# A change to a kernel

A Trainium2 kernel in raw Bass. Each change is traced through the code before it is run; then its result is given, and at the end why.

## The inputs

From the reference program:

~~~python
kernel_name = 'mk_vit_tower_cls_d1_tok_img2048_r4_435e9f'
~~~

The reference program's inputs, by name, type and shape:

~~~text
x: float32 [8, 256, 64, 2]
cls_tok: float32 [1, 1, 512]
L0_tok_log_dt: float32 [256]
L0_tok_B_ri: float32 [256, 64, 2]
L0_tok_inv_A_real: float32 [256, 64]
L0_tok_A_imag: float32 [256, 64]
L0_attn_Wq: float32 [512, 512]
L0_attn_bq: float32 [512]
L0_attn_Wk: float32 [512, 512]
L0_attn_bk: float32 [512]
L0_attn_Wv: float32 [512, 512]
L0_attn_bv: float32 [512]
L0_attn_Wo: float32 [512, 512]
L0_attn_bo: float32 [512]
L0_attn_spiral_weight: float32 [16]
L0_attn_helix_rotation: float32 [512]
L0_ffn_router_w: float32 [512, 8]
L0_ffn_router_b: float32 [8]
L0_ffn_expert_w: float32 [8, 512, 512]
L0_ffn_expert_b: float32 [8, 512]
L0_ffn_out_w: float32 [512, 512]
L0_ffn_out_b: float32 [512]
~~~

## The kernel

This version passes the check below. Parts that the changes do not touch are left out, as marked.

~~~python
from contextlib import ExitStack
import concourse.bass as bass
from concourse import mybir
F32 = mybir.dt.float32
F32R = mybir.dt.float32r
ALU = mybir.AluOpType
ACT = mybir.ActivationFunctionType
AX_X = mybir.AxisListType.X
P = 128
BANK = 512
EPS = 1e-5
TWO_PI_HI = 6.28125
# ... lines 13 to 15 left out
def vit_tower_kernel(nc, x, cls_tok, log_dt, B_ri, inv_A_real, A_imag, Wq, bq, Wk, bk, Wv, bv, Wo, bo,
                     spiral, rot, router_w, router_b, expert_w, expert_b, out_w, out_b, out):
    NB, NH_SSM, NS, _ = x.shape
    D = Wq.shape[0]
    NHEAD = spiral.shape[0]
    DH = D // NHEAD
    NE = router_w.shape[1]
    KC = D // P
    HPC = P // DH
    HALVES = NH_SSM // P
# ... lines 26 to 29 left out
    NA = 8
    NBP = D // NA
    NLOW = NBP // 4
    NZ = 7
    PIECE = 8
    PIECES = (NBP - NLOW) // PIECE + NB
    LOW_TURNS = NLOW // 4
    TURNS = LOW_TURNS + 2 * PIECES
    TILES = NB * HALVES
    CLS = TILES
    HB = 16
    GROUP = NB // 2
    CHUNKS = HALVES * 2 * 2
    SEL = 2
# ... lines 44 to 53 left out
    FIRST_BANKS = (0, 1, 2, 3, 6, 7, 4, 5)
    UNITS = KC * HALVES
    assert S2 == P and NBP * NA == D and NB * NA == 64 and HALVES == 2 and DH == 32
    with ExitStack() as whole:
        def sb(scope, name, shape, dt=F32):
            return scope.enter_context(nc.sbuf_tensor(name, shape, dt))
        def sem(name):
            return whole.enter_context(nc.semaphore(name))
        ps = whole.enter_context(nc.psum_tensor("ps", [P, 8, BANK], F32))
# ... lines 63 to 75 left out
        with ExitStack() as in_startup:
# ... lines 77 to 80 left out
            mask = sb(in_startup, "mask", [P, KC, P])
        tok = sb(whole, "tok", [P, TILES + 1, D])
# ... lines 83 to 89 left out
        before = sb(whole, "before", [P, P])
# ... lines 91 to 107 left out
        wq_raw, wqT_hi, wqT_lo = turned_matrix("wq")
        wk_raw, wkT_hi, wkT_lo = turned_matrix("wk")
        wv_raw, wvT_hi, wvT_lo = turned_matrix("wv")
        wo_raw, woT_hi, woT_lo = turned_matrix("wo")
# ... lines 112 to 115 left out
        bv_col = sb(attn, "bv_col", [P, KC])
        xc_hi = sb(attn, "xc_hi", [P, KC, 2], F32R)
        xc_lo = sb(attn, "xc_lo", [P, KC, 2], F32R)
        u_sb = sb(attn, "u_sb", [P, D])
# ... lines 120 to 139 left out
        rT = sb(mk, "rT", [P, P, NBP])
        with ExitStack() as early:
            rcol = sb(early, "rcol", [P, 2, KC])
# ... lines 143 to 147 left out
            vc_hi = sb(early, "vc_hi", [P, KC, 2], F32R)
            vc_lo = sb(early, "vc_lo", [P, KC, 2])
            bvc_hi = sb(early, "bvc_hi", [P, KC], F32R)
            bvc_neg = sb(early, "bvc_neg", [P, KC])
            vblk_hi = sb(early, "vblk_hi", [P, KC, P], F32R)
            vblk_lo = sb(early, "vblk_lo", [P, KC, P], F32R)
            bo_row = sb(early, "bo_row", [1, D])
            e16 = sb(early, "e16", [1, P])
        lT = sb(mk, "lT", [P, P, NB * NA])
        so = sb(mk, "so", [P, 2, HB * NBP])
# ... lines 158 to 166 left out
        at = attn
# ... lines 168 to 239 left out
        signals = {
# ... lines 241 to 317 left out
            "dve_onehot": "the slots' tiles times the tokens' tiles, then two pieces of the slots' places, one-hot",
# ... lines 319 to 323 left out
            "dve_bias_added": "an expert's bias added",
# ... lines 325 to 330 left out
            "pe_cls_x": "the class row's column, then it less its high part",
            "pe_table_turned": "a bank of turned tables",
            "pe_tokens": "token values of four channels, half of their rows",
            "pe_x_turned": "a turned tile",
            "pe_qk": "q or k of a chunk",
            "pe_cls_value": "the class value, then it less its high part",
            "pe_u": "the class value and biases through Wo",
# ... lines 338 to 344 left out
            "pe_projected": "a tile through Wo",
            "pe_cls_projected": "the class rows through Wo",
# ... lines 347 to 353 left out
            "pe_comb_turned": "a turned combined tile",
            "pe_out": "a tile through the output matrix",
# ... lines 356 to 362 stand in the diff
            "loaded_wo": "Wo",
            "loaded_bo": "bo",
            "loaded_cls": "the class token",
            "loaded_cls_row": "the class token, for its norm",
            "loaded_tokens0": "the first batch's tokens",
            "loaded_near": "the tokens of the rest of the first channels",
            "loaded_far": "the tokens of the other channels",
            "loaded_router": "the router",
            "loaded_out_bias": "the output bias",
            "loaded_biases": "the experts' biases",
# ... lines 373 to 379 left out
        st_h = [sem(f"stored_h{i}") for i in range(2)]
        got_x = [sem(f"got_x{i}") for i in range(2)]
        st_y = [sem(f"st_y{i}") for i in range(2)]
# ... lines 383 to 392 stand in the diff
            step(0, 0, True)
            step(1, 1, True)
            with engine.Fori(1, LOOPED) as pair:
# ... lines 396 to 401 left out
        def _(sp):
            whole.enter_context(nc.allow_non_contiguous_dma(reason="a few hundred words of parameters"))
            sp.dma_start(cls_in[0:NB, :], cls_tok[0, :, :].broadcast_to([NB, D])).then_inc(s["loaded_cls_row"], 16)
            sp.dma_start(ldt[:, :], log_dt.rearrange("(f p) -> p f", p=P)).then_inc(s["loaded_ssm"], 16)
# ... lines 406 to 421 stand in the diff
            sp.dma_start(x_in[:, :, :, :], x[:, 0:P].rearrange("c p n r -> p c n r")).then_inc(s["loaded_x0"], 16)
            sp.wait_ge(s["pool_u_zeroed"], 1)
            for k in range(SEL):
                sp.dma_start(y_slots[(SLOTS + k) * P:(SLOTS + k + 1) * P, :], u_sb[:, :]).then_inc(st_h[k], 16)
            sp.dma_start(rb[:, :], router_b.rearrange("(a n) -> a n", a=1).broadcast_to([P, NE])
                         ).then_inc(s["loaded_router"], 16)
            sp.wait_ge(s["pool_routing_const"], 1)
# ... lines 429 to 457 stand in the diff
                         ).then_inc(s["loaded_out_bias"], 16)
            sp.wait_ge(s["pool_cls_zeroed"], 1)
            sp.dma_start(tok[0:NB, CLS, :], cls_tok[0, :, :].broadcast_to([NB, D])).then_inc(s["loaded_cls"], 16)
# ... lines 461 to 463 left out
            def keep_h(m, st):
                sp.wait_ge(s["pool_out_bias"], 2 * m + st + 1)
                sp.dma_start(h_dram[st * NB + m], h_ob[:, st, :]).then_inc(st_h[st], 16)
            def keep_xn(m, st):
                sp.wait_ge(s["dve_xn"], 2 * m + st + 1)
                t = st * NB + m
                sp.dma_start(xn_dram[t * P:(t + 1) * P, :], tok[:, t, :]).then_inc(s["stored_xn"], 16)
# ... lines 471 to 494 left out
            sp.dma_start(h_dram[CLS], h_ob[:, 0, :]).then_inc(st_h[0], 16)
            sp.wait_ge(s["dve_xn"], NT)
            sp.dma_start(xn_dram[CLS * P:, :], tok[:, CLS, :]).then_inc(s["stored_xn"], 16)
            sp.wait_ge(s["pe_logits"], NT)
            sp.wait_ge(st_h[0], 16 * (NB + 2))
            sp.wait_ge(st_h[1], 16 * (NB + 1))
# ... lines 501 to 519 left out
        def _(pool):
            pool.memset(u_sb[:, :], 0.0).then_inc(s["pool_u_zeroed"], 1)
# ... lines 522 to 532 left out
            pool.iota(tile_of[:, :], pattern=[[1, NT], [0, SEL]], base=0, channel_multiplier=0,
# ... lines 534 to 536 left out
            pool.iota(spare[:, :], pattern=[[P, SEL]], base=SLOTS * P + 1, channel_multiplier=1,
# ... lines 538 to 543 left out
            pool.affine_select(out=spare[:, :], in_=spare[:, :], compare_op=ALU.is_ge, fill=0.0, base=-NB,
                               pattern=[[0, SEL]], channel_multiplier=1).then_inc(s["pool_routing_const"], 1)
# ... lines 546 to 552 left out
            pool.memset(mask[:, :, :], 1.0).then_inc(s["pool_filled"], 1)
            pool.memset(e16[:, :], 0.0).then_inc(s["pool_filled"], 1)
            pool.wait_ge(s["pool_filled"], 2)
            pool.affine_select(out=mask[:, :, :], in_=mask[:, :, :], compare_op=ALU.is_ge, fill=0.0, base=0,
                               pattern=[[P, KC], [-DH, P]], channel_multiplier=1).then_inc(s["pool_filled"], 1)
            pool.memset(e16[:, NHEAD:NHEAD + 1], 1.0).then_inc(s["pool_e_row"], 1)
# ... lines 559 to 561 left out
            pool.affine_select(out=mask[:, :, :], in_=mask[:, :, :], compare_op=ALU.is_ge, fill=0.0, base=DH - 1,
                               pattern=[[-P, KC], [DH, P]], channel_multiplier=-1).then_inc(s["pool_head_mask"], 1)
            n_angle = [0]
            def link(ins):
# ... lines 566 to 572 stand in the diff
            link(pool.tensor_scalar(turns[:, :, :], turns[:, :, :], ROUND_MAGIC, None, ALU.add))
            link(pool.tensor_scalar(turns[:, :, :], turns[:, :, :], ROUND_MAGIC, None, ALU.subtract))
            link(pool.tensor_scalar(angle_part[:, :, :], turns[:, :, :], -TWO_PI_HI, None, ALU.mult))
            link(pool.tensor_tensor(angle[:, :, :], bc(rcol[:, 0:1, :], both), angle_part[:, :, :], ALU.add))
# ... lines 577 to 580 left out
                               ).then_inc(s["pool_angles"], 1)
            pool.wait_ge(s["act_sines"], 1)
# ... lines 583 to 588 stand in the diff
                pool.wait_ge(s["dve_ln_step"], n * 5 + 5)
                pool.tensor_tensor(lnr[:, 1, :], lnr[:, 0, :], mhalf[:, :], ALU.pow).then_inc(s["pool_step"], 1)
            pool.wait_ge(s["pool_constants"], 1)
# ... lines 592 to 598 stand in the diff
            pool.wait_ge(s["pool_filled"], 6)
            for t, n in ((pclsT, BODY), (pccT, P)):
                pool.affine_select(out=t[:, :], in_=t[:, :], compare_op=ALU.not_equal, fill=1.0, base=-NHEAD,
                                   pattern=[[0, n]], channel_multiplier=1).then_inc(s["pool_constants"], 1)
            pool.memset(prb[:, :, :, BODY:KPAD], 0.0).then_inc(s["pool_constants"], 1)
            def keep_cls(c, u):
                pool.wait_ge(s["dve_normed"], c * UNITS + u + 1)
                column = prb[:, u % 2, :, BODY]
                dst = pcls_early[:, u, :] if u < 3 else pcls[:, u % 2, u // 2 * HPC:(u // 2 + 1) * HPC]
                pool.tensor_tensor(dst, column, ones[:, 0, :], ALU.mult).then_inc(s["pool_key_col"], 1)
            def move_early(c, first):
# ... lines 610 to 612 left out
                pool.tensor_tensor(pcls[:, :, 0:HPC], pcls_early[:, 0:2, :], ones[:, :, :], ALU.mult)
                pool.tensor_tensor(pcls[:, 0, HPC:2 * HPC], pcls_early[:, 2, :], ones[:, 0, :], ALU.mult
                                   ).then_inc(s["pool_key_moved"], 1)
            def cls_cols(c, gr):
                if gr == 0:
                    pool.wait_ge(s["dve_cls_pT"], c + 1)
                column = ptc[:, :, gr * HPC:(gr + 1) * HPC].rearrange("p t h -> p h t")
                pool.tensor_tensor(pts[:, gr * HPC:(gr + 1) * HPC, :, BODY], column, ones[:, :, :].rearrange("p t h -> p h t"), ALU.mult
                                   ).then_inc(s["pool_cls_cols"], 1)
            def body(c, first, last):
                for u in range(UNITS):
# ... lines 624 to 631 left out
                    if u in (4, 5) and not first:
                        pool.wait_ge(s["dve_residual"], 2 * (c - 1) + u - 3)
                        pool.wait_ge(st_h[u - 4], 16 * c)
# ... lines 635 to 639 left out
            def add_bias(m, st):
                pool.tensor_tensor(h_ob[:, st, :], tok[:, st * NB + m, :], ob[:, :], ALU.add).then_inc(s["pool_out_bias"], 1)
# ... lines 642 to 645 left out
            pool.memset(tok[:, CLS, :], 0.0).then_inc(s["pool_cls_zeroed"], 1)
# ... lines 647 to 652 left out
            for st in range(HALVES):
                pool.wait_ge(s["dve_residual"], 2 * last + st + 1)
                pool.wait_ge(st_h[st], 16 * NB)
# ... lines 656 to 659 left out
            pool.wait_ge(st_h[0], 16 * (NB + 1))
            pool.tensor_tensor(h_ob[:, 0, :], tok[:, CLS, :], ob[:, :], ALU.add).then_inc(s["pool_out_bias"], 1)
# ... lines 662 to 677 left out
            for done in st_y:
                pool.wait_ge(done, 16 * SLOTS // 2)
            for t in range(NT):
                if t >= 2:
                    pool.wait_ge(s["dve_combined"], 2 * (t - 1))
                for k in range(SEL):
                    pool.indirect_dma_start(
                        out=rows[:, 2 * (t % 2) + k, :], out_offset=None, in_=y_slots,
                        in_offset=bass.IndirectOffsetOnAxis(ap=slot_of[:, SEL * t + k:SEL * t + k + 1], axis=0)
                        ).then_inc(got_y[t % 2], 16)
        @block.scalar
        def _(act):
            act.wait_ge(s["loaded_ssm"], 64)
            act.activation(prm[:, 0, :, :], iar[:, :, :], ACT.Exp).then_inc(s["act_exp_params"], 1)
            act.activation(dt2[:, 0, :], ldt[:, :], ACT.Exp).then_inc(s["act_exp_params"], 1)
# ... lines 693 to 700 stand in the diff
                    act.activation(dst[:, ic, :], ps[:, 4 + ic, :], ACT.Copy).then_inc(s["act_w_high"], 1)
            def w_low(n, dst):
                for ic in range(KC):
                    act.wait_ge(s["pe_w_rest"], n * KC + ic + 1)
                    act.activation(dst[:, ic, :], ps[:, 4 + ic, :], ACT.Copy).then_inc(s["act_w_low"], 1)
            def w_scale(raw, scale):
                for o in range(KC):
# ... lines 708 to 754 stand in the diff
                               ACT.Copy).then_inc(s["act_table_kept"], 1)
            def keep_pieces(hf, p0, p1):
                for p in range(p0, p1):
                    for k in range(2):
                        n = hf * TURNS + LOW_TURNS + 2 * p + k
                        if p < PIECES - NB:
                            turned(n, rT, NLOW + PIECE * p + 4 * k)
                        else:
                            turned(n, lT, (p - (PIECES - NB)) * NA + 4 * k)
            def keep_tokens(g):
# ... lines 765 to 781 stand in the diff
                turned(TURNS + q, rT, 4 * q)
            keep_pieces(1, 0, upper + GROUP)
            keep_tokens(2)
            keep_pieces(1, upper + GROUP, PIECES)
            keep_tokens(3)
            def hi_xT(n, bank, st):
                act.wait_ge(s["pe_x_turned"], n + 1)
                act.activation(xT_hi[:, :, st * P:st * P + P], ps[:, bank, :].rearrange("p (k t) -> p k t", k=KC),
                               ACT.Copy).then_inc(s["act_xT_high"], 1)
            act.activation(xT_hi[:, :, BODY:KPAD], xc_hi[:, :, :].bitcast(F32), ACT.Copy).then_inc(s["act_xT_high"], 1)
            hi_xT(0, 0, 0)
            hi_xT(1, 1, 1)
            def hi_qk(c, m, first=False):
                ci, bank = m // 2, FIRST_BANKS[m] if first else 7 - m % 2
                act.wait_ge(s["pe_qk"], c * 2 * KC + m + 1)
                dst, bias = (q_hi, q_bias) if m % 2 == 0 else (k_hi, k_bias)
                act.activation(dst[:, ci, :], ps[:, bank, 0:KPAD], ACT.Identity, bias=bias[:, ci:ci + 1]
                               ).then_inc(s["act_qk_high"], 1)
# ... lines 800 to 806 stand in the diff
                    if j % 2 == 0:
                        act.wait_ge(s["dve_max"], 2 * n + j // 2 + 1)
                    e = act.activation(prb[:, u % 2, j, 0:KEYS], ps[:, j, 0:KEYS], ACT.Exp,
                                       bias=negmax[:, u % 2, j:j + 1], accum_out=rowsum[:, u % 2, j:j + 1])
                e.then_inc(s["act_exp"], 1)
            def keep_pt(c, u, b):
                act.wait_ge(s["pe_p_turned"], 2 * (c * UNITS + u) + b + 1)
                ci, st = u // 2, u % 2
                slot = ci * HPC + 2 * b
                act.activation(pts[:, slot:slot + 2, :, st * P:(st + 1) * P],
                               ps[:, 4, :].rearrange("p (h t s) -> p h t s", h=2, t=HALVES),
                               ACT.Copy).then_inc(s["act_pT_kept"], 1)
            def keep_v(c, st):
                act.wait_ge(s["pe_values"], c * HALVES + st + 1)
                act.activation(v_sb[:, st, :], ps[:, 7, :], ACT.Copy).then_inc(s["act_v_kept"], 1)
            def hi_ot(c, gr):
                act.wait_ge(s["pe_pv"], c * KC + gr + 1)
                act.activation(oT_hi[:, gr, :], ps[:, 5, 0:BODY], ACT.Copy).then_inc(s["act_oT_high"], 1)
# ... lines 825 to 887 left out
            def hi_expert(e):
                act.wait_ge(ld_ew[e], 16)
                act.activation(ew_hi[:, e, :, :], ew[:, e, :, :], ACT.Copy).then_inc(s["act_expert_high"], 1)
            def hi_turned(bank, u, done):
                act.activation(xnT_hi[:, u, :, :], ps[:, bank, :].rearrange("p (k t) -> p k t", k=KC), ACT.Copy
                               ).then_inc(s[done], 1)
# ... lines 894 to 914 left out
            act.activation(of_tile[:, :, 1, :], hit[:, :, :], ACT.Copy, scale=part[:, 0:1]).then_inc(s["act_places"], 1)
# ... lines 916 to 918 left out
            act.activation(ow_hi[:, :, :], ow[:, :, :], ACT.Copy).then_inc(s["act_out_w_high"], 1)
# ... lines 920 to 960 left out
        def _(dve):
# ... lines 962 to 1055 left out
            for hf in range(HALVES):
# ... lines 1057 to 1062 left out
                for lv in range(1, 4):
# ... lines 1064 to 1068 left out
                    put(dve.tensor_tensor(tmp, bc(r_low[:, 0:n, 1:2, :], part_shape),
                                          bc(zt[:, lv, hf].unsqueeze(1), part_shape), ALU.mult))
# ... lines 1071 to 1077 left out
                for p in range(PIECES):
# ... lines 1079 to 1081 left out
                    if p < upper:
                        k, j = 4 + p // 2, PIECE * (p % 2)
                        first, second, done = r_low[:, j:j + PIECE, 0:1, :], r_low[:, j:j + PIECE, 1:2, :], "dve_r_upper"
                        by, by_t = bc(zs[:, k, hf].unsqueeze(1), shape), bc(zt[:, k, hf].unsqueeze(1), shape)
                    else:
                        if p == upper:
                            dve.wait_ge(s["loaded_x0" if hf == 0 else "loaded_x1"], 16)
                        if p == upper + 2:
                            dve.wait_ge(s["dve_r_upper"], (hf + 1) * upper)
                            dve.wait_ge(s["pe_table_turned"], hf * TURNS + LOW_TURNS)
                        c = p - upper
                        first, second = (x_in[:, c, :, i].unsqueeze(1).unsqueeze(1) for i in range(2))
                        by, by_t, done = w_pow[:, hf, 0], w_pow[:, hf, 1], "dve_l_product"
                    dve.tensor_tensor(to[:, 0], bc(first, shape), by, ALU.mult)
                    dve.tensor_tensor(to[:, 1], bc(second, shape), by_t, ALU.mult).then_inc(s[done], 1)
            def ln(n, tiles, rows):
                for i, t in enumerate(tiles):
                    dve.bn_stats(lnst[0:rows, i, :], tok[0:rows, t, :]).then_inc(s["dve_ln_step"], 1)
# ... lines 1100 to 1103 left out
                dve.tensor_scalar(lnr[0:rows, 0, :], lnmv[0:rows, :, 1], EPS, None, ALU.add).then_inc(s["dve_ln_step"], 1)
            def ln_apply(n, tiles, rows):
                dve.wait_ge(s["pool_step"], n + 1)
                for i, t in enumerate(tiles):
                    dve.tensor_scalar(xhat[0:rows, i, :], tok[0:rows, t, :], lnmv[0:rows, i, 0:1],
                                      lnr[0:rows, 1, i:i + 1], ALU.subtract, ALU.mult).then_inc(s["dve_xhat"], 1)
# ... lines 1110 to 1116 stand in the diff
            ln_apply(0, (0, NB), P)
            def lo_xT(n, bank, st):
# ... lines 1119 to 1123 left out
            def lo_qk(c, m, first=False):
                ci, bank = m // 2, FIRST_BANKS[m] if first else 7 - m % 2
                dve.wait_ge(s["act_qk_high"], c * 2 * KC + m + 1)
                dst, hi, bias = (q_lo, q_hi, q_bias) if m % 2 == 0 else (k_lo, k_hi, k_bias)
                dve.scalar_tensor_tensor(out=dst[:, ci, :], in0=ps[:, bank, 0:KPAD], scalar=bias[:, ci:ci + 1],
                                         in1=hi[:, ci, :].bitcast(F32), op0=ALU.add, op1=ALU.subtract
# ... lines 1130 to 1132 left out
            dve.wait_ge(s["pool_head_mask"], 1)
            dve.wait_ge(s["dve_qk_low"], 2 * KC)
            for ci in range(KC):
                dve.tensor_scalar(qblk_hi[:, ci, :], mask[:, ci, :], q_hi[:, ci, BODY:KEYS].bitcast(F32), None,
                                  ALU.mult).then_inc(s["dve_spread"], 1)
                dve.tensor_scalar(qblk_lo[:, ci, :], mask[:, ci, :], q_lo[:, ci, BODY:KEYS].bitcast(F32), None,
# ... lines 1139 to 1146 left out
            def norm(c, u):
# ... lines 1148 to 1151 left out
                for j in range(HPC):
# ... lines 1153 to 1159 left out
            def residual(c, st, bank):
                dve.wait_ge(s["pe_projected"], c * HALVES + st + 1)
                t = tok[:, st * NB + c, :]
                dve.tensor_tensor(t, ps[:, bank, :], t, ALU.add).then_inc(s["dve_residual"], 1)
            def residual_stats(m, st):
                dve.bn_stats(st2[:, st, :], tok[:, st * NB + m, :]).then_inc(s["dve_stats2"], 1)
# ... lines 1166 to 1170 left out
            def normalise(m, st):
                dve.wait_ge(s["pool_out_bias"], 2 * m + st + 1)
                dve.wait_ge(s["pool_rstd"], m + 1)
                t = tok[:, st * NB + m, :]
                dve.tensor_scalar(t, t, mv2[:, st, 0:1], rs2[:, 1, st:st + 1], ALU.subtract, ALU.mult
                                  ).then_inc(s["dve_xn"], 1)
            def tck_copy(c):
                dve.wait_ge(s["pe_key_turned"], c + 1)
                dve.tensor_copy(pclsT[0:NHEAD, :], ps[0:NHEAD, 6, 64:64 + BODY]).then_inc(s["dve_key_probs"], 1)
            def before_norm(c, u, first, last):
                if u == 0:
                    if not first:
# ... lines 1183 to 1189 stand in the diff
                    if not last:
                        dve.wait_ge(s["dve_ln_step"], c * 5 + 7)
# ... lines 1192 to 1197 left out
                        dve.tensor_scalar(lnr[:, 0, :], lnmv[:, :, 1], EPS, None, ALU.add).then_inc(s["dve_ln_step"], 1)
                if u == 2:
# ... lines 1200 to 1202 left out
                    dve.tensor_reduce(cstat[:, 0:1], ps[0:NHEAD, 6, 0:KEYS], AX_X, ALU.max, negate=True
                                      ).then_inc(s["dve_cls_max"], 1)
                if u == 3:
# ... lines 1206 to 1209 left out
                    dve.tensor_copy(ptc[:, :, :], ps[:, 6, 0:2 * NHEAD].rearrange("p (t h) -> p t h", t=2)
# ... lines 1211 to 1215 left out
                if u == 6:
                    lo_ot(c, 0)
                    if not last:
# ... lines 1219 to 1225 stand in the diff
            def after_norm(c, u, first, last):
                if u == 0:
                    if not first:
                        lo_qk(c, 6)
                    if not last:
                        dve.bn_stats(lnst[:, 1, :], tok[:, NB + c + 1, :]).then_inc(s["dve_ln_step"], 1)
                if u == 1 and not last:
                    dve.wait_ge(s["pool_step"], c + 2)
                    for i in range(2):
                        dve.tensor_scalar(xhat[:, i, :], tok[:, i * NB + c + 1, :], lnmv[:, i, 0:1], lnr[:, 1, i:i + 1],
                                          ALU.subtract, ALU.mult).then_inc(s["dve_xhat"], 1)
                if u == 2:
# ... lines 1238 to 1243 left out
                    dve.tensor_copy(pccT[0:NHEAD, bass.ds(c, 1)], pc_row[:, BODY:BODY + 1]).then_inc(s["dve_cls_step"], 1)
# ... lines 1245 to 1301 left out
            dve.tensor_tensor(tok[0:NB, CLS, :], ps[0:NB, 6, :], tok[0:NB, CLS, :], ALU.add).then_inc(s["dve_attn_done"], 1)
            dve.wait_ge(s["dve_attn_done"], 1)
            dve.bn_stats(stc[:, :], tok[:, CLS, :]).then_inc(s["dve_stats2"], 1)
# ... lines 1305 to 1315 left out
            def lo_turned(bank, u, done):
                dve.tensor_tensor(xnT_lo[:, u, :, :], ps[:, bank, :].rearrange("p (k t) -> p k t", k=KC),
                                  xnT_hi[:, u, :, :].bitcast(F32), ALU.subtract).then_inc(s[done], 1)
# ... lines 1319 to 1387 left out
            dve.tensor_tensor(hit[:, :, :], bc(iota_i[:, :].unsqueeze(1), [P, COLS, SLOTS]),
                              bc(slot_tile[:, :].unsqueeze(2), [P, COLS, SLOTS]), ALU.is_equal).then_inc(s["dve_hit"], 1)
# ... lines 1390 to 1394 left out
            for c0, c1 in ((0, SPLIT), (SPLIT, COLS)):
                shape = [P, c1 - c0, P]
                dve.tensor_tensor(of_place[:, c0:c1, :], bc(iota_p[:, :].unsqueeze(1), shape),
                                  bc(slot_place[:, c0:c1].unsqueeze(2), shape), ALU.is_equal).then_inc(s["dve_onehot"], 1)
# ... lines 1399 to 1474 left out
        def _(pe):
            pe.wait_ge(s["pool_identity"], 2)
            def w_turn(raw, n):
                for ic in range(KC):
                    if n > 0:
                        pe.wait_ge(s["act_w_low"], (n - 1) * KC + ic + 1)
                    for o in range(KC):
                        mm = pe.matmul(ps[:, 4 + ic, o * P:(o + 1) * P], raw[:, o, ic * P:(ic + 1) * P], ident[:, :],
                                       is_transpose=True, start=(o == 0), stop=(o == KC - 1), skip_group_check=True)
                    mm.then_inc(s["pe_w_turned"], 1)
            def less_high(out_ap, high):
                return pe.matmul(out_ap, nident[:, :], high, start=False, stop=True, skip_group_check=True)
            def w_rest(high, n):
                for ic in range(KC):
                    pe.wait_ge(s["act_w_high"], n * KC + ic + 1)
                    less_high(ps[:, 4 + ic, :], high[:, ic, :]).then_inc(s["pe_w_rest"], 1)
            def turn(n, parts):
                if n >= 4:
                    pe.wait_ge(s["act_table_kept"], n - 3)
                for k, part in enumerate(parts):
                    for q in range(4):
                        mm = pe.matmul(ps[:, n % 4, q * P:(q + 1) * P], part(q), ident[:, :], is_transpose=True,
                                       start=(k == 0 and q == 0), stop=(k == len(parts) - 1 and q == 3),
                                       skip_group_check=True)
                mm.then_inc(s["pe_table_turned"], 1)
            def turn_low(hf):
                pe.wait_ge(s["dve_r_low"], hf + 1)
                for n in range(LOW_TURNS):
                    turn(hf * TURNS + n, [lambda i, n=n: r_low[:, 4 * n + i, :, :].rearrange("p s n -> p (s n)")])
            def turn_pieces(hf, p0, p1):
                upper = PIECES - NB
                for p in range(p0, p1):
                    if p < upper:
                        pe.wait_ge(s["dve_r_upper"], hf * upper + p + 1)
                    else:
                        pe.wait_ge(s["dve_l_product"], hf * NB + p - upper + 1)
                    of = slots[SLOT_OF[p]]
                    for k in range(2):
# ... lines 1513 to 1523 stand in the diff
                            mm = pe.matmul(ps[q * 32:(q + 1) * 32, 4 + 2 * (n % 2) + i // 8, (i % 8) * NBP:(i % 8 + 1) * NBP],
# ... lines 1525 to 1579 stand in the diff
            turn_pieces(1, PIECES - GROUP, PIECES)
            tokens(3)
# ... lines 1582 to 1585 left out
            pe.wait_ge(s["act_table_kept"], HALVES * TURNS - 2)
# ... lines 1587 to 1589 left out
            def qk(c, m, bank):
                hi, lo = (wqT_hi, wqT_lo) if m % 2 == 0 else (wkT_hi, wkT_lo)
                ci = m // 2
                for ic in range(KC):
                    w = slice(ci * P, (ci + 1) * P)
                    mm = split3(ps[:, bank, 0:KPAD], (hi[:, ic, w], lo[:, ic, w]),
                                (xT_hi[:, ic, :], xT_lo[:, ic, :]), ic == 0, ic == KC - 1)
# ... lines 1597 to 1606 left out
            pe.wait_ge(s["act_table_kept"], HALVES * TURNS)
            pe.wait_ge(s["act_tokens_kept"], CHUNKS)
# ... lines 1609 to 1611 left out
            def scores(c, u):
                ci, st = u // 2, u % 2
                if st == 0:
                    pe.wait_ge(s["dve_qk_low"], c * 2 * KC + 2 * ci + 2)
                for a, b in ((q_hi, k_hi), (q_lo, k_hi), (q_hi, k_lo)):
                    for j in range(HPC):
# ... lines 1618 to 1796 left out
            for q, tiles in enumerate(QUADS):
                for t in tiles:
# ... lines 1799 to 1804 left out
                    turn(tok[:, t], n % 4).then_inc(s["pe_xn_turned"], 1)
# ... lines 1806 to 1885 left out
~~~

## The check

Each version is built for the chip and then run in the instruction-level simulator with its race detector on. The run must end, and the outputs must be finite and agree with the reference within bounds. A version can fail by a data race, a semaphore race, a deadlock, NaN or inf, wrong values, a read of memory that it has not written, or a refusal by the build. The simulator fills memory that was never written with NaN and refuses most reads of bytes that still belong to an earlier tile. The race detector takes semaphore waits and drains, with what follows from them, as order. Queue order serves between TensorE's matmuls and transposes, except in the row-tile case below; on another engine it does not order a compute instruction's write after an earlier compute instruction's read, whatever the distance. It also counts as data races, when nothing orders them, two engines on one PSUM bank and 32-partition quadrant, reads included; two matmuls from different row tiles of one tiling mode into one bank and quadrant; and two Pool instructions in which different Q7 cores both read or both write the same 16 partitions, the cores being counted from each operand's start partition. A wait on an engine's compute instruction covers its earlier compute instructions. Most reads of SBUF or PSUM bytes last written under another tensor's name are refused, padding included.

## Change 1, to the kernel above

~~~diff
--- before.py
+++ after.py
@@ -356,7 +356,8 @@
             "loaded_ssm": "parameters of the state space model",
             "loaded_x0": "x of the first channel half",
             "loaded_x1": "x of the second",
-            "loaded_vectors": "rotations, spirals and biases",
+            "loaded_angles": "rotations and spirals",
+            "loaded_vectors": "biases of q, k and v",
             "loaded_wq": "Wq",
             "loaded_wk": "Wk",
             "loaded_wv": "Wv",
@@ -383,10 +384,15 @@
         got_y = [sem(f"got_y{i}") for i in range(2)]
         ld_ew = [sem(f"loaded_expert{e}") for e in range(NE)]
         s_row = [sem(f"stored_rows{i}") for i in range(2)]
-        tok_dram = nc.dram_tensor("tok_dram", [HALVES, NB * NA, P, NBP], F32).ap()
+        tok0_dram = nc.dram_tensor("tok0_dram", [P, P // 2, NBP], F32).ap()
+        tok1_dram = nc.dram_tensor("tok1_dram", [NB * NA, P, NBP], F32).ap()
         h_dram = nc.dram_tensor("h_dram", [NT, P, D], F32).ap()
         xn_dram = nc.dram_tensor("xn_dram", [NT * P, D], F32).ap()
         y_slots = nc.dram_tensor("y_slots", [(SLOTS + SEL) * P, D], F32).ap()
+        def store_rows(engine, n, q):
+            first, at = (n // 2 - 2) * GROUP * NA, q * 32 + n % 2 * HB
+            engine.dma_start(tok1_dram[first:first + GROUP * NA, at:at + HB, :],
+                             so[q * 32:(q + 1) * 32, n % 2, :].rearrange("r (h b) -> r h b", h=HB)).then_inc(s_row[n % 2], 16)
         def of_end(t):
             return h_early[:, t, :] if t < EARLY_H else h_late[:, t - EARLY_H, :]
         def tiles_in_pairs(engine, step):
@@ -406,16 +412,16 @@
             sp.dma_start(iar[:, :, :], inv_A_real.rearrange("(f p) n -> p f n", p=P)).then_inc(s["loaded_ssm"], 16)
             sp.dma_start(aim[:, :, :], A_imag.rearrange("(f p) n -> p f n", p=P)).then_inc(s["loaded_ssm"], 16)
             sp.dma_start(b_in[:, :, :, :], B_ri.rearrange("(f p) n r -> p f n r", p=P)).then_inc(s["loaded_ssm"], 16)
-            sp.dma_start(wv_raw[:, :, :], Wv.rearrange("(o p) i -> p o i", p=P)).then_inc(s["loaded_wv"], 16)
-            sp.dma_start(rcol[:, 0, :], rot.rearrange("(k p) -> p k", p=P)).then_inc(s["loaded_vectors"], 16)
+            sp.dma_start(rcol[:, 0, :], rot.rearrange("(k p) -> p k", p=P)).then_inc(s["loaded_angles"], 16)
             for j in range(HPC):
                 sp.dma_start(rcol[j * DH:(j + 1) * DH, 1, :],
                              spiral.rearrange("(k j) -> j k", j=HPC)[j:j + 1, :].broadcast_to([DH, KC])
-                             ).then_inc(s["loaded_vectors"], 16)
-            sp.dma_start(wo_raw[:, :, :], Wo.rearrange("(o p) i -> p o i", p=P)).then_inc(s["loaded_wo"], 16)
+                             ).then_inc(s["loaded_angles"], 16)
+            sp.dma_start(wv_raw[:, :, :], Wv.rearrange("(o p) i -> p o i", p=P)).then_inc(s["loaded_wv"], 16)
             sp.dma_start(q_bias[:, :], bq.rearrange("(k p) -> p k", p=P)).then_inc(s["loaded_vectors"], 16)
             sp.dma_start(k_bias[:, :], bk.rearrange("(k p) -> p k", p=P)).then_inc(s["loaded_vectors"], 16)
             sp.dma_start(bv_col[:, :], bv.rearrange("(k p) -> p k", p=P)).then_inc(s["loaded_vectors"], 16)
+            sp.dma_start(wo_raw[:, :, :], Wo.rearrange("(o p) i -> p o i", p=P)).then_inc(s["loaded_wo"], 16)
             sp.dma_start(wq_raw[:, :, :], Wq.rearrange("(o p) i -> p o i", p=P)).then_inc(s["loaded_wq"], 16)
             sp.dma_start(wk_raw[:, :, :], Wk.rearrange("(o p) i -> p o i", p=P)).then_inc(s["loaded_wk"], 16)
             sp.dma_start(bo_row[:, :], bo.rearrange("(a d) -> a d", a=1)).then_inc(s["loaded_bo"], 16)
@@ -429,29 +435,32 @@
             sp.dma_start(rw32[:, :, 0:NE], router_w.rearrange("(k p) e -> p k e", p=P)).then_inc(s["loaded_router"], 16)
             sp.wait_ge(s["dve_l_product"], NB)
             sp.dma_start(x_in[:, :, :, :], x[:, P:2 * P].rearrange("c p n r -> p c n r")).then_inc(s["loaded_x1"], 16)
-            def store_group(g):
-                hf, first = g // 2, g % 2 * GROUP * NA
-                for k in range(2):
-                    n = 2 * g + k
-                    sp.wait_ge(s["act_tokens_kept"], n + 1)
-                    sp.dma_start(
-                        tok_dram[hf, first:first + GROUP * NA].rearrange("r (q i) b -> q r i b", q=4)[:, :, k * HB:(k + 1) * HB, :],
-                        so[:, n % 2, :].rearrange("p (i b) -> p i b", i=HB)).then_inc(s_row[n % 2], 16)
             def load_tokens(hf, c):
                 done = "loaded_tokens0" if c == 0 else "loaded_near" if c < GROUP else "loaded_far"
-                sp.dma_start(tok[:, hf * NB + c, :].rearrange("h (a b) -> h a b", a=NA),
-                             tok_dram[hf, c * NA:(c + 1) * NA, :, :].rearrange("a h b -> h a b")).then_inc(s[done], 16)
-            for g in range(2):
-                store_group(g)
+                if hf == 0:
+                    for q in range(2):
+                        sp.dma_start(tok[q * 64:(q + 1) * 64, c, :].rearrange("h (a b) -> h a b", a=NA),
+                                     tok0_dram[q * 64 + c * NA:q * 64 + (c + 1) * NA, :, :].rearrange("a h b -> h a b")
+                                     ).then_inc(s[done], 16)
+                else:
+                    sp.dma_start(tok[:, NB + c, :].rearrange("h (a b) -> h a b", a=NA),
+                                 tok1_dram[c * NA:(c + 1) * NA, :, :].rearrange("a h b -> h a b")).then_inc(s[done], 16)
+            for n in range(4):
+                sp.wait_ge(s["act_tokens_kept"], n + 1)
+                sp.dma_start(tok0_dram[:, n * HB:(n + 1) * HB, :], so[:, n % 2, :].rearrange("r (h b) -> r h b", h=HB)
+                             ).then_inc(s_row[n % 2], 16)
             for row in s_row:
                 sp.wait_ge(row, 16 * 2)
             sp.wait_ge(s["dve_r_upper"], 2 * (PIECES - NB))
             for c in range(NB):
                 load_tokens(0, c)
             for g in range(2, 4):
-                store_group(g)
+                for n in (2 * g, 2 * g + 1):
+                    sp.wait_ge(s["act_tokens_kept"], n + 1)
+                    for q in range(2):
+                        store_rows(sp, n, q)
                 for row in s_row:
-                    sp.wait_ge(row, 16 * (g + 1))
+                    sp.wait_ge(row, 16 * (2 + 4 * (g - 1)))
                 for c in range((g - 2) * GROUP, (g - 1) * GROUP):
                     load_tokens(1, c)
             sp.dma_start(ob[:, :], out_b.rearrange("(a n) -> a n", a=1).broadcast_to([P, D])
@@ -566,7 +575,7 @@
                 n_angle[0] += 1
                 ins.then_inc(s["pool_angle_step"], 1)
                 pool.wait_ge(s["pool_angle_step"], n_angle[0])
-            pool.wait_ge(s["loaded_vectors"], 16 * (4 + HPC))
+            pool.wait_ge(s["loaded_angles"], 16 * (1 + HPC))
             both = [P, 2, KC]
             for i, shift in enumerate((0.0, 0.25)):
                 link(pool.tensor_scalar(turns[:, i, :], rcol[:, 0, :], 1.0 / (TWO_PI_HI + TWO_PI_LO), shift, ALU.mult, ALU.add))
@@ -583,6 +592,7 @@
             link(pool.tensor_tensor(q_scale[:, :], sines[:, 1, :], rcol[:, 1, :], ALU.mult))
             link(pool.tensor_scalar(q_scale[:, :], q_scale[:, :], float(DH) ** -0.5, None, ALU.mult))
             pool.tensor_scalar(k_scale[:, :], sines[:, 0, :], 1.0, None, ALU.mult).then_inc(s["pool_angles"], 1)
+            pool.wait_ge(s["loaded_vectors"], 16 * 3)
             pool.tensor_tensor(q_bias[:, :], q_bias[:, :], q_scale[:, :], ALU.mult).then_inc(s["pool_angles"], 1)
             pool.tensor_tensor(k_bias[:, :], k_bias[:, :], sines[:, 0, :], ALU.mult).then_inc(s["pool_angles"], 1)
             def ln_pow(n):
@@ -592,7 +602,7 @@
             ln_pow(0)
             pool.wait_ge(s["pe_tokens"], CHUNKS)
             for row in s_row:
-                pool.wait_ge(row, 16 * CHUNKS // 2)
+                pool.wait_ge(row, 16 * 10)
             pool.memset(ones[:, :, :], 1.0).then_inc(s["pool_filled"], 1)
             pool.memset(pclsT[:, :], 0.0).then_inc(s["pool_filled"], 1)
             pool.memset(pccT[:, :], 0.0).then_inc(s["pool_filled"], 1)
@@ -693,8 +703,6 @@
             act.wait_ge(s["pool_identity"], 2)
             act.activation(nident[:, :], ident[:, :], ACT.Copy, scale=-1.0).then_inc(s["act_neg_ident"], 1)
             class_column = ps[:, 0, 0:KC * NB].rearrange("p (k t) -> p k t", k=KC)[:, :, 0:2]
-            act.wait_ge(s["pe_cls_x"], 1)
-            act.activation(xc_hi[:, :, :], class_column, ACT.Copy).then_inc(s["act_cls_x"], 1)
             def w_high(n, dst):
                 for ic in range(KC):
                     act.wait_ge(s["pe_w_turned"], n * KC + ic + 1)
@@ -708,47 +716,55 @@
                     act.activation(raw[:, o, :], raw[:, o, :], ACT.Copy, scale=scale[:, o:o + 1]
                                    ).then_inc(s["act_w_scaled"], 1)
             w_high(0, wvT_hi)
-            act.wait_ge(s["pe_cls_x"], 2)
-            act.activation(xc_lo[:, :, :], class_column, ACT.Copy).then_inc(s["act_cls_x"], 1)
+            act.wait_ge(s["pe_cls_x"], 1)
+            act.activation(xc_hi[:, :, :], class_column, ACT.Copy).then_inc(s["act_cls_x"], 1)
             w_low(0, wvT_lo)
             act.wait_ge(s["pool_angles"], 1)
             act.activation(sines[:, :, :], angle[:, :, :], ACT.Sin).then_inc(s["act_sines"], 1)
             w_high(1, woT_hi)
             w_low(1, woT_lo)
+            act.wait_ge(s["pe_cls_x"], 2)
+            act.activation(xc_lo[:, :, :], class_column, ACT.Copy).then_inc(s["act_cls_x"], 1)
             act.wait_ge(s["loaded_wq"], 16)
             act.wait_ge(s["pool_angles"], 2)
             w_scale(wq_raw, q_scale)
-            value = ps[:, 1, 0:2 * KC].rearrange("p (k t) -> p k t", k=KC)
-            act.wait_ge(s["pe_cls_value"], 1)
-            act.activation(vc_hi[:, :, :], value, ACT.Copy).then_inc(s["act_cls_value"], 1)
-            act.activation(bvc_hi[:, :], bv_col[:, :], ACT.Copy).then_inc(s["act_cls_value"], 1)
-            act.wait_ge(s["pool_head_mask"], 1)
-            act.wait_ge(s["act_cls_value"], 2)
-            for ci in range(KC):
-                act.activation(vblk_hi[:, ci, :], mask[:, ci, :], ACT.Copy, scale=vc_hi[:, ci, 0:1].bitcast(F32)
-                               ).then_inc(s["act_vblk"], 1)
-            act.activation(bvc_neg[:, :], bvc_hi[:, :].bitcast(F32), ACT.Copy, scale=-1.0).then_inc(s["act_cls_value"], 1)
-            act.wait_ge(s["pe_cls_value"], 2)
-            act.activation(vc_lo[:, :, :], value, ACT.Copy).then_inc(s["act_cls_value"], 1)
-            act.wait_ge(s["act_cls_value"], 4)
-            for ci in range(KC):
-                act.activation(vblk_lo[:, ci, :], mask[:, ci, :], ACT.Copy, scale=vc_lo[:, ci, 0:1]
-                               ).then_inc(s["act_vblk"], 1)
-            act.wait_ge(s["act_vblk"], 2 * KC)
-            act.activation(vblk_hi[:, :, NHEAD:NHEAD + 1], bvc_hi[:, :].bitcast(F32).unsqueeze(2), ACT.Copy
-                           ).then_inc(s["act_vblk"], 1)
-            for ci in range(KC):
-                act.activation(vblk_lo[:, ci, NHEAD:NHEAD + 1], bv_col[:, ci:ci + 1], ACT.Identity,
-                               bias=bvc_neg[:, ci:ci + 1]).then_inc(s["act_vblk"], 1)
             w_high(2, wqT_hi)
-            w_low(2, wqT_lo)
-            for k in range(SEL):
-                act.wait_ge(st_h[k], 16)
-            act.wait_ge(s["pe_u"], 1)
-            act.activation(u_sb[0:32, :], ps[0:32, 2, :], ACT.Copy).then_inc(s["act_u"], 1)
             act.wait_ge(s["loaded_wk"], 16)
             act.wait_ge(s["pool_angles"], 4)
             w_scale(wk_raw, k_scale)
+            w_low(2, wqT_lo)
+            act.activation(bvc_hi[:, :], bv_col[:, :], ACT.Copy).then_inc(s["act_cls_value"], 1)
+            w_high(3, wkT_hi)
+            w_low(3, wkT_lo)
+            act.wait_ge(s["act_cls_value"], 1)
+            act.activation(bvc_neg[:, :], bvc_hi[:, :].bitcast(F32), ACT.Copy, scale=-1.0).then_inc(s["act_cls_value"], 1)
+            value = ps[:, 5, 0:2 * KC].rearrange("p (k t) -> p k t", k=KC)
+            def value_high():
+                act.wait_ge(s["pe_cls_value"], 1)
+                act.activation(vc_hi[:, :, :], value, ACT.Copy).then_inc(s["act_cls_value"], 1)
+                act.wait_ge(s["pool_head_mask"], 1)
+                act.wait_ge(s["act_cls_value"], 3)
+                for ci in range(KC):
+                    act.activation(vblk_hi[:, ci, :], mask[:, ci, :], ACT.Copy, scale=vc_hi[:, ci, 0:1].bitcast(F32)
+                                   ).then_inc(s["act_vblk"], 1)
+            def value_low():
+                act.wait_ge(s["pe_cls_value"], 2)
+                act.activation(vc_lo[:, :, :], value, ACT.Copy).then_inc(s["act_cls_value"], 1)
+                act.wait_ge(s["act_cls_value"], 4)
+                for ci in range(KC):
+                    act.activation(vblk_lo[:, ci, :], mask[:, ci, :], ACT.Copy, scale=vc_lo[:, ci, 0:1]
+                                   ).then_inc(s["act_vblk"], 1)
+                act.wait_ge(s["act_vblk"], 2 * KC)
+                act.activation(vblk_hi[:, :, NHEAD:NHEAD + 1], bvc_hi[:, :].bitcast(F32).unsqueeze(2), ACT.Copy
+                               ).then_inc(s["act_vblk"], 1)
+                for ci in range(KC):
+                    act.activation(vblk_lo[:, ci, NHEAD:NHEAD + 1], bv_col[:, ci:ci + 1], ACT.Identity,
+                                   bias=bvc_neg[:, ci:ci + 1]).then_inc(s["act_vblk"], 1)
+            def keep_u():
+                for k in range(SEL):
+                    act.wait_ge(st_h[k], 16)
+                act.wait_ge(s["pe_u"], 1)
+                act.activation(u_sb[0:32, :], ps[0:32, 4, :], ACT.Copy).then_inc(s["act_u"], 1)
             def turned(n, dst, col):
                 act.wait_ge(s["pe_table_turned"], n + 1)
                 act.activation(dst[:, :, col:col + 4], ps[:, n % 4, :].rearrange("p (q h) -> p h q", q=4),
@@ -765,17 +781,22 @@
                 for n in (2 * g, 2 * g + 1):
                     act.wait_ge(s["pe_tokens"], n + 1)
                     if n >= 2:
-                        act.wait_ge(s_row[n % 2], 16 * (n // 2))
+                        act.wait_ge(s_row[n % 2], 16 * (n // 2 if n < 6 else 6))
                     for k in range(2):
                         e = act.activation(so[:, n % 2, k * BANK:(k + 1) * BANK], ps[:, 4 + 2 * (n % 2) + k, :], ACT.Copy)
                     e.then_inc(s["act_tokens_kept"], 1)
+                    if g >= 2:
+                        act.wait_ge(s["act_tokens_kept"], n + 1)
+                        for q in range(2, 4):
+                            store_rows(act, n, q)
             upper = PIECES - NB
+            value_high()
             for q in range(LOW_TURNS):
                 turned(q, rT, 4 * q)
-            w_high(3, wkT_hi)
-            keep_pieces(0, 0, 2)
-            w_low(3, wkT_lo)
-            keep_pieces(0, 2, PIECES)
+            value_low()
+            keep_pieces(0, 0, 4)
+            keep_u()
+            keep_pieces(0, 4, PIECES)
             for g in range(2):
                 keep_tokens(g)
             for q in range(LOW_TURNS):
@@ -800,7 +821,7 @@
             for m in range(2 * KC):
                 hi_qk(0, m, True)
             for row in s_row:
-                act.wait_ge(row, 16 * CHUNKS // 2)
+                act.wait_ge(row, 16 * 10)
             def exp_unit(c, u):
                 n = c * UNITS + u
                 for j in range(HPC):
@@ -1110,7 +1131,7 @@
             dve.wait_ge(s["act_xT_high"], 1)
             dve.tensor_copy(xT_lo[:, :, BODY:KPAD], xc_lo[:, :, :].bitcast(F32)).then_inc(s["dve_xT_low"], 1)
             dve.memset(lnr[:, :, :], 1.0).then_inc(s["dve_spread"], 1)
-            dve.wait_ge(s["loaded_tokens0"], 16 * HALVES)
+            dve.wait_ge(s["loaded_tokens0"], 16 * 3)
             dve.wait_ge(s["dve_spread"], 1)
             ln(0, (0, NB), P)
             dve.wait_ge(s["pe_table_turned"], HALVES * TURNS)
@@ -1183,7 +1204,7 @@
                         lo_qk(c, 5)
                         lo_ot(c - 1, 2)
                     if first:
-                        dve.wait_ge(s["loaded_near"], 16 * (GROUP - 1) * HALVES)
+                        dve.wait_ge(s["loaded_near"], 16 * (GROUP - 1) * 3)
                     if not last:
                         dve.bn_stats(lnst[:, 0, :], tok[:, c + 1, :]).then_inc(s["dve_ln_step"], 1)
                 if u == 1:
@@ -1219,7 +1240,7 @@
                         lo_qk(c + 1, 1)
                 if u == 7:
                     if first:
-                        dve.wait_ge(s["loaded_far"], 16 * GROUP * HALVES)
+                        dve.wait_ge(s["loaded_far"], 16 * GROUP * 3)
                     lo_ot(c, 1)
                     if not last:
                         lo_qk(c + 1, 3)
@@ -1513,11 +1534,22 @@
                         turn(hf * TURNS + LOW_TURNS + 2 * p + k,
                              [lambda i, w=w, k=k, of=of: of[:, w, 4 * k + i, :, :].rearrange("p s n -> p (s n)")
                               for w in range(2)])
+            def tokens_of_half():
+                pe.wait_ge(s["act_table_kept"], TURNS)
+                for n in range(4):
+                    if n >= 2:
+                        pe.wait_ge(s["act_tokens_kept"], n - 1)
+                    for i in range(HB):
+                        for q in range(2):
+                            h = q * 64 + n * HB + i
+                            mm = pe.matmul(ps[q * 64:(q + 1) * 64, 4 + 2 * (n % 2) + i // 8, (i % 8) * NBP:(i % 8 + 1) * NBP],
+                                           lT[:, h, :], rT[:, h, :],
+                                           start=(i % 8 == 0), stop=(i % 8 == 7), skip_group_check=True)
+                    mm.then_inc(s["pe_tokens"], 1)
             def tokens(g):
                 pe.wait_ge(s["act_table_kept"], g // 2 * TURNS + LOW_TURNS + 2 * (PIECES - NB + (g % 2 + 1) * GROUP))
                 for n in (2 * g, 2 * g + 1):
-                    if n >= 2:
-                        pe.wait_ge(s["act_tokens_kept"], n - 1)
+                    pe.wait_ge(s["act_tokens_kept"], n - 1)
                     for i in range(HB):
                         for q in range(4):
                             h = q * 32 + n % 2 * HB + i
@@ -1525,55 +1557,54 @@
                                            lT[:, h, g % 2 * 32:(g % 2 + 1) * 32], rT[:, h, :],
                                            start=(i % 8 == 0), stop=(i % 8 == 7), skip_group_check=True)
                     mm.then_inc(s["pe_tokens"], 1)
+            pe.wait_ge(s["loaded_wv"], 16)
+            w_turn(wv_raw, 0)
             pe.wait_ge(s["dve_xhat_c"], 1)
             for k in range(KC):
                 mm = pe.matmul(ps[:, 0, k * NB:(k + 1) * NB], xhat_c[0:NB, k * P:(k + 1) * P], ident[0:NB, 0:NB],
                                is_transpose=True, start=(k == 0), stop=(k == KC - 1), skip_group_check=True)
             mm.then_inc(s["pe_cls_x"], 1)
-            pe.wait_ge(s["loaded_wv"], 16)
-            w_turn(wv_raw, 0)
             pe.wait_ge(s["act_neg_ident"], 1)
+            w_rest(wvT_hi, 0)
+            pe.wait_ge(s["loaded_wo"], 16)
+            w_turn(wo_raw, 1)
             pe.wait_ge(s["act_cls_x"], 1)
             less_high(ps[:, 0, 0:KC * NB].rearrange("p (k t) -> p k t", k=KC)[:, :, 0:2], xc_hi[:, :, :]
                       ).then_inc(s["pe_cls_x"], 1)
-            w_rest(wvT_hi, 0)
-            pe.wait_ge(s["loaded_wo"], 16)
-            w_turn(wo_raw, 1)
             w_rest(woT_hi, 1)
+            pe.wait_ge(s["act_w_scaled"], KC)
+            w_turn(wq_raw, 2)
+            w_rest(wqT_hi, 2)
+            pe.wait_ge(s["act_w_scaled"], 2 * KC)
+            w_turn(wk_raw, 3)
+            w_rest(wkT_hi, 3)
             def split3(out_ap, lhs, rhs, start, stop, skip=False):
                 (lh, ll), (rh, rl) = lhs, rhs
                 for i, (a, b) in enumerate(((lh, rh), (ll, rh), (lh, rl))):
                     mm = pe.matmul(out_ap, a, b, start=start and i == 0, stop=stop and i == 2, skip_group_check=skip)
                 return mm
             pe.wait_ge(s["act_cls_x"], 2)
+            pe.wait_ge(s["act_w_low"], 4 * KC)
             for ci in range(KC):
                 for ic in range(KC):
                     w = slice(ci * P, (ci + 1) * P)
-                    mm = split3(ps[:, 1, 2 * ci:2 * ci + 2], (wvT_hi[:, ic, w], wvT_lo[:, ic, w]),
+                    mm = split3(ps[:, 5, 2 * ci:2 * ci + 2], (wvT_hi[:, ic, w], wvT_lo[:, ic, w]),
                                 (xc_hi[:, ic, :], xc_lo[:, ic, :]), ci == 0 and ic == 0, ci == KC - 1 and ic == KC - 1, True)
             mm.then_inc(s["pe_cls_value"], 1)
-            pe.wait_ge(s["act_w_scaled"], KC)
-            w_turn(wq_raw, 2)
-            pe.wait_ge(s["act_cls_value"], 1)
-            less_high(ps[:, 1, 0:2 * KC], vc_hi[:, :, :].rearrange("p k t -> p (k t)")).then_inc(s["pe_cls_value"], 1)
-            w_rest(wqT_hi, 2)
+            turn_low(0)
+            pe.wait_ge(s["act_cls_value"], 3)
+            less_high(ps[:, 5, 0:2 * KC], vc_hi[:, :, :].rearrange("p k t -> p (k t)")).then_inc(s["pe_cls_value"], 1)
+            turn_pieces(0, 0, 4)
             pe.wait_ge(s["act_vblk"], 3 * KC + 1)
             pe.wait_ge(s["pool_e_row"], 1)
             pe.wait_ge(s["loaded_bo"], 16)
             for ci in range(KC):
-                split3(ps[:, 2, :], (vblk_hi[:, ci, :], vblk_lo[:, ci, :]), (woT_hi[:, ci, :], woT_lo[:, ci, :]),
+                split3(ps[:, 4, :], (vblk_hi[:, ci, :], vblk_lo[:, ci, :]), (woT_hi[:, ci, :], woT_lo[:, ci, :]),
                        ci == 0, False)
-            pe.matmul(ps[:, 2, :], e16[:, :], bo_row[:, :], start=False, stop=True).then_inc(s["pe_u"], 1)
+            pe.matmul(ps[:, 4, :], e16[:, :], bo_row[:, :], start=False, stop=True).then_inc(s["pe_u"], 1)
+            turn_pieces(0, 4, PIECES)
             pe.wait_ge(s["act_u"], 1)
-            turn_low(0)
-            pe.wait_ge(s["act_w_scaled"], 2 * KC)
-            w_turn(wk_raw, 3)
-            turn_pieces(0, 0, 2)
-            w_rest(wkT_hi, 3)
-            turn_pieces(0, 2, PIECES)
-            pe.wait_ge(s["act_w_low"], 4 * KC)
-            tokens(0)
-            tokens(1)
+            tokens_of_half()
             turn_low(1)
             turn_pieces(1, 0, PIECES - GROUP)
             tokens(2)
~~~

### Trace

**Step 1. Hunks in order.**
- Signals: `loaded_vectors` is split into `loaded_angles` and `loaded_vectors`.
- DRAM: `tok_dram` becomes `tok0_dram` [128, 64, 64] and `tok1_dram` [64, 128, 64]. New helper `store_rows` increments `s_row`.
- SP: parameter loads reordered. New token stores and loads; row waits become `16 * (2 + 4 * (g - 1))`.
- Pool: waits `loaded_angles` 16*(1+HPC), later `loaded_vectors` 48, then `s_row` 160.
- ACT: class column, weight highs and lows, and class value reordered. Value moves to bank 5 and u to bank 4. `keep_tokens` issues DMAs. Final row wait is 160.
- DVE: `loaded_tokens0` 48, `loaded_near` 16*3*3, `loaded_far` 16*4*3.
- PE: `tokens_of_half` added, `tokens(g)` loses its guard, startup reordered.

Sizes: D=512, NA=8, NBP=64, NB=8, KC=4, HPC=4, GROUP=4, LOW_TURNS=4, PIECES=14, upper=6, TURNS=32, CHUNKS=8, HB=16.

**Step 2. Parameter counts.** `loaded_angles` gets rot plus four spiral DMAs, 80 = 16*(1+4). `loaded_vectors` gets bq, bk and bv, 48. Does ACT read `bv_col` with cover? `bvc_hi` is issued after `act.wait_ge(s["pool_angles"], 4)`. Pool reaches count 3 only after `pool.wait_ge(s["loaded_vectors"], 16 * 3)`, so bv has landed.

**Step 3. Startup order, PE against ACT.** PE turns wv (`pe_w_turned` 1..4), then the class column into bank 0 (`pe_cls_x` 1), then `w_rest` 0. ACT runs `w_high(0)`, `xc_hi`, `w_low(0)`, in agreement.
PE turns wo behind `act_w_low` 1..4, waits `act_cls_x` 1, subtracts in bank 0 (`pe_cls_x` 2), then runs `w_rest` 1. ACT does sines, `w_high(1)`, `w_low(1)`, `xc_lo`. No cycle.
The wo turn between the bank 0 transposes and `less_high` touches only banks 4 to 7. The Trainium skill's PSUM page says an fp32 transpose sets the written bits and that bits are cleared per bank, so the start=False subtraction still accumulates.
For wq: `act_w_scaled` 4 is reached after `pool_angles` 2. PE turns it and ACT takes the high. ACT then scales wk (needs `pool_angles` 4, with no PE dependency printed) before `w_low(2)`. PE waits 8 and its `w_rest(2)` waits only highs. wk follows. All four end with `act_w_low` 16.

**Step 4. Class value in bank 5.** PE waits `act_cls_x` 2 and `act_w_low` 16, so bank 5 has no reader. Its only start clears the bank, and later columns find clear bits. `act_cls_value` runs bvc_hi 1, bvc_neg 2, vc_hi 3, vc_lo 4. PE's wait of 3 means ACT's first read of bank 5 has completed before `less_high` writes. Between the two PE runs `turn_low(0)` on banks 0 to 3, leaving bank 5 bits alone. Bank 0's last reader `xc_lo` is covered by `act_cls_x` 2.

**Step 5. Interleaved turns.** Can ACT and PE lock? PE: turns 0..3, wait `act_cls_value` 3, subtraction, turns 4..11 (needing `act_table_kept` 1..8), wait `act_vblk` 13, u, turns 12..31.
ACT: `value_high` (PE has already raised `pe_cls_value` 1), keep 0..3, `value_low`, keep 4..11, `keep_u`, the rest. `value_low` waits `pe_cls_value` 2, which needs only count 3. It yields 4+4+1+4 = 13. Turn 11 needs kept 8, met by ACT in this order. `keep_u` waits `pe_u`, which needs nothing later on ACT. No cycle.

**Step 6. Aliased bytes.** `early` closes before `lT` is allocated, so `vblk_*`, `bo_row`, `e16` and `rcol` may share bytes with `lT`. Does ACT now write `lT` while they live? Pieces 0..5 go to `rT`, allocated before `early` and outside it. The first `lT` write is piece 6, inside `keep_pieces(0, 4, PIECES)`, after `keep_u` waited `pe_u`.
That wait covers PE's reads of vblk, e16 and bo_row. ACT's own reads of vc_lo and bvc_neg are ordered through `act_vblk` 13, which PE waited for before u. Pool's sines reads are behind `pool_angles` 4. ACT's `k_scale` reads pass through `act_w_scaled` 8, the PE turn and `pe_w_turned`. `so` lies beyond `lT` and is written later still.
Mask is used later in any case by DVE's qblk; moving ACT's reads later does not outlast that. `slots` and their scratch are in omitted lines and their placement cannot be checked.

**Step 7. Bank 4.** u is written after `act_w_low` 16. ACT reads it in `keep_u`; PE waits `act_u` 1 before `tokens_of_half` touches banks 4 to 7. `u_sb` is overwritten after both `st_h` waits of 16. Closed.

**Step 8. `tokens_of_half`.** `act_table_kept` 32 gives complete half-0 tables. For n=0, i=0: h=0 into partitions 0..63, h=64 into 64..127, bank 4, columns 0..63. At i=8, bank 5 starts. n=1 uses banks 6 and 7. n=2 reuses 4 and 5 after `act_tokens_kept` 1; n=3 uses h=48..63 and 112..127 after 2.
`lT[:, h, :]` has 64 columns, so the output is [64, 64] and legal at starts 0 and 64. Each q's start clears its own two quadrants only. K is 128, so no separate row tiles occur. ACT's reads wait `pe_tokens` n+1 on the last matmul, and matmuls complete in order.
ACT next overwrites `rT` in `turned(TURNS+q)`, after `keep_tokens(1)` waited `pe_tokens` 4. That covers every PE read.
`tokens(2)`: n=4 waits 3, n=5 waits 4; `tokens(3)`: 5 and 6. Each is the count that frees the same pair of banks.

**Step 9. DRAM layout.** Half 0: `so` row q*64+c*8+a, columns (i, b), is stored at `tok0_dram[row, n*16+i, b]`. The load reads rows q*64+c*8 to +8, all 64 h, into partitions q*64+h. That matches h = q*64+n*16+i.
Half 1: n=5, q=3 stores `so[96:128, 1]` to rows 0..31, h 112..127, which equals q*32+16+i. n=6 has first = 32. Loads c=0..3 need rows 0..31 and c=4..7 need 32..63. All are written beforehand.

**Step 10. `s_row` counts.** Half 0 gives 32 per row. n=4 and n=5 add four DMAs to one row each, making 96; n=6 and n=7 make 160. ACT waits 16, 16, 32, 32, 96, 96, each the total then possible, before rewriting its `so` slot.
Can ACT's stores of n=6 meet SP's wait of 96? ACT issues them only after itself seeing 96, so all six earlier DMAs have landed. The same holds for ACT's n=4 stores against SP's wait of 32. ACT waits `act_tokens_kept` n+1 before its own DMA, so the data is complete. ACT is a legal HWDGE issuer.
SP issues q=0,1 for each n independently, so ACT's wait at n=6 is fed without a cycle. Pool and ACT end at 160.

**Step 11. Loads.** Per channel there are three DMAs: tokens0 48, near 144, far 192, all full totals. SP keeps `dve_r_upper` 12 before writing `tok`. DVE's second-half products precede that and depend on turns in unchanged numbering.

**Step 12. Weighing.** No printed line shows a fault. The riskiest new access is the late use of the `early` buffers beside table keeping. It is closed by `act.wait_ge(s["pe_u"], 1)` in `keep_u`, ahead of the first `lT` write at piece 6. The shared `s_row` counts follow, closed by ACT's wait of 96. The remaining doubt is omitted scratch placement and its waits. The forecast is a pass.

Verdict before the run: it passes the check (chance of passing: 83 in 100).

### Result

The version passed the check. It also gave the right result on a Trainium2 chip.

## Why change 1 passed

A near version failed with a data race:

~~~text
RaceCondition: Single-core race (core 0)
READ(tok) without proper synchronization with prior op WRITE(tok) that updates loaded_tokens0 to 48, but this READ only waited on loaded_tokens0 >= 32. The prior op is SDMA packets on HWDGE queue of SP (qSPDynamicHW) engines 0,1,2,3,4,5,6,7,8,9,10,11,12,13,14,15 (#48 on engine 0).
Prior Instruction I-114 :  SP DMACopy wait:S[stored_rows1]>=96 out=[dt.float32@tok_set+4096:[[8704, 128], [64, 8], [1, 64]]] in=[dt.float32@tok1_dram_set:[[64, 128], [8192, 8], [1, 64]]] queue=qSPDynamicHW mode=Copy oob_is_err=True cce_op=AluOpType.bypass single_packet=False ant_dge_precooked=True  update:S[loaded_tokens0]+=16
[cut]
~~~

From that version to this one:

~~~diff
--- before.py
+++ after.py
@@ -1132,5 +1132,5 @@
             dve.tensor_copy(xT_lo[:, :, BODY:KPAD], xc_lo[:, :, :].bitcast(F32)).then_inc(s["dve_xT_low"], 1)
             dve.memset(lnr[:, :, :], 1.0).then_inc(s["dve_spread"], 1)
-            dve.wait_ge(s["loaded_tokens0"], 16 * HALVES)
+            dve.wait_ge(s["loaded_tokens0"], 16 * 3)
             dve.wait_ge(s["dve_spread"], 1)
             ln(0, (0, NB), P)
@@ -1205,5 +1205,5 @@
                         lo_ot(c - 1, 2)
                     if first:
-                        dve.wait_ge(s["loaded_near"], 16 * (GROUP - 1) * HALVES)
+                        dve.wait_ge(s["loaded_near"], 16 * (GROUP - 1) * 3)
                     if not last:
                         dve.bn_stats(lnst[:, 0, :], tok[:, c + 1, :]).then_inc(s["dve_ln_step"], 1)
@@ -1241,5 +1241,5 @@
                 if u == 7:
                     if first:
-                        dve.wait_ge(s["loaded_far"], 16 * GROUP * HALVES)
+                        dve.wait_ge(s["loaded_far"], 16 * GROUP * 3)
                     lo_ot(c, 1)
                     if not last:
~~~

The easiest break was the load count. Half 0 of a channel is now loaded by two DMAs (`for q in range(2)`) and half 1 by one, so each channel adds 48 to its semaphore, where the old code added 32.

Channel 0 uses `loaded_tokens0`, and `ln(0, (0, NB), P)` reads tiles 0 and 8 of `tok`. The wait `16 * 3` is the full total. `loaded_near` covers three channels, nine DMAs, 144. `loaded_far` covers four channels, twelve DMAs, 192.

The near version kept `HALVES`, so it waited for 32, 96 and 128. Its message names the missing DMA: `tok_set+4096` is element 8*512, the half-1 tile of channel 0, read from `tok1_dram`. That DMA raises the semaphore to 48 after `stored_rows1` reaches 96, while the read waited only for 32. The near and far shortfalls were not reached in that run; they are likely the same fault.

The deciding rule is that a wait must cover every DMA whose bytes are read. The counts come from the code and the missed order from the message. The Trainium skill's DMA page adds that only the full increment shows that data has landed. The old kernel was protected because two DMAs per channel matched `HALVES`.

The simulator and the chip run both passed.

The trace in hindsight. The forecast was right. Step 11 decided it: three DMAs per channel give 48, 144 and 192, and the near version's failure confirms that the first of these totals matters; the other two were not reached there. It was brief for the place where the change could most easily break, and step 12 ranked other places as riskier.

The step 10 totals of 32, 96 and 160 recount correctly.



Step 6 left the placement of `slots` and scratch open because those lines are left out. Step 3 relied on there being no PE dependency printed for `pool_angles` 4. The pass settles both for the checked run, and the chip result agrees.

To carry over. To carry over is this: when a change splits a load into more DMAs on the same semaphore, recount the DMAs per tile and check that every consumer's wait covers all the DMAs whose bytes it reads, as the new full totals 48, 144 and 192 do here.
